# A change to a kernel

A Trainium2 kernel in Tile. Each change is traced through the code before it is run; then its result is given, and at the end why.

## The inputs

The reference program's inputs, by name, type and shape:

~~~text
L0_attn_x: float32 [4, 2048, 256]
L0_attn_qkv_w: float32 [256, 768]
L0_attn_qkv_b: float32 [768]
L0_attn_out_w: float32 [256, 256]
L0_attn_out_b: float32 [256]
L0_ffn_gate_w: float32 [16, 256]
L0_ffn_gate_bias: float32 [16]
L0_ffn_w1: float32 [16, 192, 256]
L0_ffn_w2: float32 [16, 256, 192]
L0_ffn_w3: float32 [16, 192, 256]
L0_ffn_ws1: float32 [192, 256]
L0_ffn_ws2: float32 [256, 192]
L0_ffn_ws3: float32 [192, 256]
L0_c: float32 [4, 256]
L0_wmod: float32 [256, 1536]
~~~

## The kernel

This version passes the check below.

~~~python
from contextlib import ExitStack
import concourse.bass as bass
import concourse.tile as tile
from concourse import mybir
from concourse.masks import make_causal_mask, make_identity
from concourse._compat import with_exitstack
F32 = mybir.dt.float32
FR = mybir.dt.float32r
BF = mybir.dt.bfloat16
U32 = mybir.dt.uint32
I32 = mybir.dt.int32
AF = mybir.ActivationFunctionType
ALU = mybir.AluOpType
AX = mybir.AxisListType
P = 128
B, T, D = 4, 2048, 256
H, HD = 16, 16
NG = 4
BT = 512
NQ = T // BT
NB = B * NQ
E, I = 16, 192
EW = 2 * 2 * I + 2 * D
N = B * T
TT = 512
REG = N + TT
NT = (4 * N + E * (TT - 1)) // TT
VG = 4 * (HD + 1) + 16
SCALE = HD**-0.5
EPS = 1e-5
NEG = -1e30
class Background:
    def __init__(self):
        self.queue = []
        self.bank = 0
        self.pulled = 0
    def add(self, gen):
        self.queue.append(gen)
        if len(self.queue) == 1:
            self.ready()
    def ready(self):
        if self.queue:
            self.bank = next(self.queue[0])
    def pull(self, n=1, banks=99):
        used = 0
        while n > 0 and self.queue and used + self.bank <= banks:
            used += self.bank
            n -= 1
            self.pulled += 1
            try:
                self.bank = next(self.queue[0])
            except StopIteration:
                self.queue.pop(0)
                self.bank = 0
                self.ready()
        return used
    def drain(self, to=0):
        while len(self.queue) > to:
            self.pull(1)
@with_exitstack
def adaln_attention_moe(
    ctx: ExitStack,
    tc: tile.TileContext,
    x: bass.AP,
    qkv_w: bass.AP,
    qkv_b: bass.AP,
    out_w: bass.AP,
    out_b: bass.AP,
    gate_w: bass.AP,
    gate_bias: bass.AP,
    w_all: bass.AP,
    c: bass.AP,
    wmod: bass.AP,
    rope: bass.AP,
    before: bass.AP,
    small: bass.AP,
    out: bass.AP,
):
    nc = tc.nc
    PSUM = bass.MemoryType.PSUM
    const = ctx.enter_context(tc.tile_pool(name="const", bufs=1))
    dram = ctx.enter_context(tc.tile_pool(name="dram", bufs=1, space=bass.MemoryType.DRAM))
    ident = const.tile([P, P], F32, name="ident")
    make_identity(nc, ident)
    mhalf = const.tile([P, 4], F32, name="mhalf")
    nc.vector.memset(mhalf, -0.5)
    cT = const.tile([P, 2, B], F32, name="cT")
    nc.sync.dma_start(cT, c)
    gwT = const.tile([P, 2, E], F32, name="gwT")
    nc.sync.dma_start(gwT, gate_w)
    gbias = const.tile([P, E], F32, name="gbias")
    nc.sync.dma_start(gbias, gate_bias.partition_broadcast(P))
    bef = const.tile([P, E, E], F32, name="bef")
    nc.sync.dma_start(bef, before.partition_broadcast(P))
    sml = const.tile([P, 3, E], F32, name="sml")
    nc.sync.dma_start(sml, small.partition_broadcast(P))
    befb = const.tile([P, E, E], BF, name="befb")
    nc.vector.tensor_copy(befb, bef)
    iota, first, steps = (sml[:, k, :] for k in range(3))
    iota_p = const.tile([P, 1], F32, name="iota_p")
    nc.gpsimd.iota(iota_p, [[0, 1]], base=0, channel_multiplier=1, allow_small_or_imprecise_dtypes=True)
    earlier = const.tile([P, P], BF, name="earlier")
    nc.gpsimd.memset(earlier, 1.0)
    nc.gpsimd.affine_select(
        out=earlier, in_=earlier, compare_op=ALU.is_gt, fill=0.0, base=0,
        pattern=[[1, P]], channel_multiplier=-1,
    )
    ones = const.tile([P, P], BF, name="ones")
    nc.vector.memset(ones, 1.0)
    xs = dram.tile([E * REG, D], F32, name="xs")
    yd = dram.tile([NT * TT, D], F32, name="yd")
    with tc.tile_pool(name="zero", bufs=1) as zp:
        zeros = zp.tile([P, TT // P * D], F32, name="zeros")
        nc.vector.memset(zeros, 0.0)
        for e in range(E):
            nc.scalar.dma_start(
                xs[e * REG : e * REG + TT, :].rearrange("(p t) d -> p (t d)", p=P), zeros
            )
    mod = const.tile([P, 4, B], F32, name="mod")
    def gate(pool, g, name):
        sign = pool.tile(list(g.shape), F32, name=f"sign{name}")
        nc.vector.tensor_scalar(sign, g, 0.0, 2.0, ALU.is_ge, ALU.mult)
        nc.vector.tensor_scalar_add(sign, sign, -1.0)
        mag = pool.tile(list(g.shape), F32, name=f"mag{name}")
        nc.vector.tensor_scalar_mul(mag, g, -1.0)
        nc.vector.tensor_max(mag, mag, g)
        nc.vector.tensor_scalar_max(mag, mag, 0.25)
        nc.vector.tensor_mul(g, sign, mag)
    with tc.tile_pool(name="modw", bufs=1) as mw, tc.tile_pool(
        name="modp", bufs=1, space=PSUM
    ) as mp:
        wm = mw.tile([P, 2, 6 * D], F32, name="wm")
        nc.sync.dma_start(wm, wmod.rearrange("(k p) n -> p k n", p=P))
        sg = mw.tile([P, 2, B], F32, name="sg")
        nc.scalar.activation(sg, cT, AF.Sigmoid)
        nc.vector.tensor_mul(sg, sg, cT)
        pm = mp.tile([P, 4, B], F32, name="pm")
        for m in range(4):
            for k in range(2):
                nc.tensor.matmul(
                    pm[:, m, :],
                    lhsT=wm[:, k, m * P : (m + 1) * P],
                    rhs=sg[:, k, :],
                    start=(k == 0),
                    stop=(k == 1),
                )
        nc.vector.tensor_copy(mod, pm)
        nc.vector.tensor_scalar_add(mod[:, 2:4, :], mod[:, 2:4, :], 1.0)
        rows = mw.tile([B, 4, D], F32, name="rows")
        for m in range(4):
            pr = mp.tile([B, D], F32, name=f"pr{m}")
            for k in range(2):
                nc.tensor.matmul(
                    pr,
                    lhsT=sg[:, k, :],
                    rhs=wm[:, k, (2 + m) * D : (3 + m) * D],
                    start=(k == 0),
                    stop=(k == 1),
                )
            nc.vector.tensor_copy(rows[:, m, :], pr)
        nc.vector.tensor_scalar_add(rows[:, 2, :], rows[:, 2, :], 1.0)
        gate(mw, rows[:, 0, :], "a")
        gate(mw, rows[:, 3, :], "b")
        rowd = dram.tile([B, 4 * D], F32, name="rowd")
        nc.sync.dma_start(rowd, rows.rearrange("b m d -> b (m d)"))
    x1d = [dram.tile([P, 4 * D], F32, name=f"x1d{n}") for n in range(NB)]
    hTd = [dram.tile([P, 2 * BT], F32, name=f"hTd{n}") for n in range(NB)]
    rowx = const.tile([P, NB, 4, 4], U32, name="rowx")
    wts = const.tile([P, NB, 4, 4], F32, name="wts")
    run = const.tile([P, E], F32, name="run")
    nc.vector.tensor_copy(run, first)
    between = const.tile([1, 1], F32, name="between")
    def normalise(xb, pools, xn=None):
        mv = pools.tile([P, 4, 2], F32, tag="mv", name="mv")
        for t in range(4):
            st = pools.tile([P, 6], F32, tag="bst", name="bst")
            nc.vector.bn_stats(st, xb[:, t, :])
            nc.vector.bn_aggr(mv[:, t, :], st)
        yield 0
        rs = pools.tile([P, 4], F32, tag="rs", name="rs")
        nc.vector.tensor_scalar_add(rs, mv[:, :, 1], EPS)
        nc.gpsimd.tensor_tensor(rs, rs, mhalf, ALU.pow)
        yield 0
        if xn is None:
            xn = pools.tile([P, 4, D], F32, tag="xn", name="xn", bufs=1)
        for t in range(4):
            nc.vector.tensor_scalar(
                xn[:, t, :], xb[:, t, :], mv[:, t, 0:1], rs[:, t : t + 1], ALU.subtract, ALU.mult
            )
        return xn
    def transposed(rows, to, pools, psum, tag, evict):
        hT = pools.tile([P, 2, BT], F32, tag=to, name=to, bufs=1)
        for k in range(2):
            if k:
                yield 1
            pt = psum.tile([P, BT], F32, tag=tag, name="pt")
            for t in range(4):
                nc.tensor.transpose(
                    pt[:, t * P : (t + 1) * P], rows[:, t, k * P : (k + 1) * P], ident
                )
            evict(hT[:, k, :], pt, k)
        return hT
    def route(lg, tp):
        sc = tp.tile([P, 4, E], F32, tag="sc", name="sc")
        nc.scalar.activation(sc, lg, AF.Exp, scale=-1.0)
        yield 0
        nc.vector.tensor_scalar_add(sc, sc, 1.0)
        nc.vector.reciprocal(sc, sc)
        sb = tp.tile([P, 4, E], F32, tag="sb", name="sb")
        nc.vector.tensor_add(sb, sc, gbias.unsqueeze(1).to_broadcast([P, 4, E]))
        sg = sb.rearrange("p t (g e) -> p (t g) e", e=4)
        prs = tp.tile([P, 16, 6], F32, tag="prs", name="prs", bufs=1)
        nc.vector.tensor_add(prs[:, :, 0:3], sg[:, :, 0:3], sg[:, :, 1:4])
        nc.vector.tensor_add(prs[:, :, 3:5], sg[:, :, 0:2], sg[:, :, 2:4])
        nc.vector.tensor_add(prs[:, :, 5:6], sg[:, :, 0:1], sg[:, :, 3:4])
        gs = tp.tile([P, 4, 4], F32, tag="gs", name="gs")
        nc.vector.tensor_reduce(gs.rearrange("p t g -> p (t g)"), prs, AX.X, ALU.max)
        yield 0
        def ranks(v, k, allowed):
            full = [P, 4, k, k]
            other = v.unsqueeze(2).to_broadcast(full)
            own = v.unsqueeze(3).to_broadcast(full)
            eng = nc.gpsimd if k == E else nc.vector
            gt = tp.tile(full, BF, tag=f"gt{k}", name=f"gt{k}", bufs=1)
            nc.vector.tensor_tensor(gt, other, own, ALU.is_gt)
            eq = tp.tile(full, BF, tag=f"eq{k}", name=f"eq{k}", bufs=1)
            nc.vector.tensor_tensor(eq, other, own, ALU.is_equal)
            if k == E:
                yield 0
            eng.tensor_tensor(
                eq, eq, befb[:, :k, :k].unsqueeze(1).to_broadcast(full), ALU.mult
            )
            if k == E:
                yield 0
            eng.tensor_tensor(gt, gt, eq, ALU.add)
            if k == E:
                yield 0
            if allowed is not None:
                eng.tensor_tensor(gt, gt, allowed.unsqueeze(2).to_broadcast(full), ALU.mult)
            if k == E:
                yield 0
                yield 0
            rk = tp.tile([P, 4, k], F32, tag=f"rk{k}", name=f"rk{k}")
            nc.vector.tensor_reduce(rk, gt, AX.X, ALU.add)
            return rk
        rg = yield from ranks(gs, 4, None)
        am = tp.tile([P, 4, E], BF, tag="am", name="am")
        nc.vector.tensor_scalar(
            am.rearrange("p t (g e) -> p (t g) e", e=4),
            rg.rearrange("p t g -> p (t g)").unsqueeze(2).to_broadcast([P, 16, 4]),
            2.0,
            None,
            ALU.is_lt,
        )
        yield 0
        re = yield from ranks(sb, E, am)
        yield 0
        ch = tp.tile([P, 4, E], F32, tag="ch", name="ch")
        nc.vector.scalar_tensor_tensor(ch, re, 4.0, am, ALU.is_lt, ALU.mult)
        w = tp.tile([P, 4, E], F32, tag="w", name="w")
        nc.vector.tensor_mul(w, ch, sc)
        den = tp.tile([P, 4], F32, tag="den", name="den")
        nc.vector.tensor_reduce(den, w, AX.X, ALU.add)
        nc.vector.tensor_scalar_add(den, den, 1e-20)
        nc.vector.reciprocal(den, den)
        nc.vector.tensor_mul(w, w, den.unsqueeze(2).to_broadcast([P, 4, E]))
        nc.vector.tensor_scalar_mul(w, w, 2.5)
        yield 0
        return re, ch, w
    modbs = [None]
    def send(n, xp, tp, psum, tag):
        yield 0
        xb = xp.tile([P, 4, D], F32, tag="xs", name="xb")
        nc.sync.dma_start(xb.rearrange("p t d -> p (t d)"), x1d[n])
        for _ in range(3):
            yield 0
        if n % NQ == 0:
            modb = tp.tile([P, 2, D], F32, tag="modb", name="modb", bufs=1)
            nc.sync.dma_start(
                modb.rearrange("p m d -> p (m d)"), rowd[n // NQ, D : 3 * D].partition_broadcast(P)
            )
            modbs[0] = modb
        h = yield from normalise(xb, tp, xb)
        yield 0
        for m, op in ((1, ALU.mult), (0, ALU.add)):
            for t in (slice(0, 2), slice(2, 4)):
                nc.gpsimd.tensor_tensor(
                    h[:, t], h[:, t], modbs[0][:, m, :].unsqueeze(1).to_broadcast([P, 2, D]), op
                )
                yield 0
        yield 1
        def evict(to, pt, k):
            nc.scalar.copy(to, pt)
        hT = yield from transposed(h, "hT2", tp, psum, tag, evict)
        nc.sync.dma_start(hTd[n], hT.rearrange("p k t -> p (k t)"))
        yield 0
        yield 1
        lg = psum.tile([P, 4, E], F32, tag=tag, name="lg")
        for t in range(4):
            for k in range(2):
                nc.tensor.matmul(
                    lg[:, t, :],
                    lhsT=hT[:, k, t * P : (t + 1) * P],
                    rhs=gwT[:, k, :],
                    start=(k == 0),
                    stop=(k == 1),
                )
        re, ch, w = yield from route(lg, tp)
        chb = tp.tile([P, 4, E], BF, tag="chb", name="chb")
        nc.vector.tensor_copy(chb, ch)
        yield 0
        yield 1
        pk = psum.tile([P, 2, 4, E], F32, tag=tag, name="pk")
        for k, m in enumerate((earlier, ones)):
            nc.tensor.matmul(
                pk[:, k].rearrange("p t e -> p (t e)"),
                lhsT=m,
                rhs=chb.rearrange("p t e -> p (t e)"),
                start=True,
                stop=True,
            )
        pos = tp.tile([P, 4, E], F32, tag="pos", name="pos")
        for t in range(4):
            nc.vector.tensor_add(pos[:, t, :], pk[:, 0, t, :], run)
            nc.vector.tensor_add(run, run, pk[:, 1, t, :])
        full = [P, 4, 4, E]
        sel = tp.tile(full, F32, tag="sel", name="sel", bufs=1)
        nc.vector.tensor_tensor(
            sel,
            re.unsqueeze(2).to_broadcast(full),
            iota[:, :4].unsqueeze(1).unsqueeze(3).to_broadcast(full),
            ALU.is_equal,
        )
        nc.vector.tensor_mul(sel, sel, ch.unsqueeze(2).to_broadcast(full))
        yield 0
        for of, to in ((pos, rowx), (w, wts)):
            each = tp.tile(full, F32, tag="each", name="each", bufs=1)
            nc.vector.tensor_mul(each, sel, of.unsqueeze(2).to_broadcast(full))
            got = tp.tile([P, 4, 4], F32, tag="got", name="got", bufs=1)
            nc.vector.tensor_reduce(got, each, AX.X, ALU.add)
            nc.vector.tensor_copy(to[:, n], got)
        yield 0
        for t in range(4):
            for j in range(4):
                s_ = nc.gpsimd.indirect_dma_start(
                    out=xs[:, :],
                    out_offset=bass.IndirectOffsetOnAxis(ap=rowx[:, n, t, j : j + 1], axis=0),
                    in_=h[:, t, :],
                    in_offset=None,
                )
                tc.declare_no_dep(s_.ins, group="rows", reason="rows are distinct")
                tc.add_to_no_dep_group("rows", s_.ins)
                nc.gpsimd.memset(between, 0.0)
                if (t, j) != (3, 3):
                    yield 0
    qd = [dram.tile([2 * NG * P, BT], F32, name=f"qd{n}") for n in range(NB)]
    kd = [dram.tile([2 * NG * P, BT], F32, name=f"kd{n}") for n in range(NB)]
    vd = [dram.tile([P, NG, 4, VG], F32, name=f"vd{n}") for n in range(NB)]
    with ExitStack() as actx:
        acst = actx.enter_context(tc.tile_pool(name="acst", bufs=1))
        kvp = actx.enter_context(tc.tile_pool(name="kv", bufs=3))
        xp = actx.enter_context(tc.tile_pool(name="xa", bufs=1))
        tp = actx.enter_context(tc.tile_pool(name="ta", bufs=2))
        ep = actx.enter_context(tc.tile_pool(name="ea", bufs=5))
        psp = actx.enter_context(tc.tile_pool(name="ps", bufs=3, space=PSUM))
        pop = actx.enter_context(tc.tile_pool(name="po", bufs=1, space=PSUM))
        wps = actx.enter_context(tc.tile_pool(name="wps", bufs=1, space=PSUM))
        EN = mybir.EngineType
        actx.enter_context(tc.manual_schedule(engines={EN.PE, EN.Activation, EN.DVE, EN.Pool}))
        idb = acst.tile([P, P], BF, name="idb")
        nc.vector.tensor_copy(idb, ident)
        mask = acst.tile([P, 4, P], BF, name="mask")
        make_causal_mask(nc, mask[:, 0, :], NEG)
        for t in range(1, 4):
            nc.vector.tensor_copy(mask[:, t, :], mask[:, 0, :])
        pick = acst.tile([P, P], FR, name="pick")
        nc.vector.memset(pick.bitcast(F32), 0.0)
        for j in range(4):
            nc.vector.memset(pick[32 * j : 32 * j + 2, :].bitcast(F32), 1.0)
        wqkv = acst.tile([P, 2, 3 * D], F32, name="wqkv")
        nc.sync.dma_start(wqkv, qkv_w.rearrange("(k p) n -> p k n", p=P))
        bqkv = acst.tile([P, 3 * D], F32, name="bqkv")
        nc.sync.dma_start(bqkv, qkv_b.partition_broadcast(P))
        wo = acst.tile([P, 2, D], F32, name="wo")
        nc.sync.dma_start(wo, out_w)
        ob = acst.tile([P, D], F32, name="ob")
        nc.sync.dma_start(ob, out_b.partition_broadcast(P))
        rp = acst.tile([P, T // P, 2, 2, HD // 2], F32, name="rp")
        nc.sync.dma_start(rp, rope)
        mparts, mbs = [], []
        for n in range(2):
            t_ = acst.tile([P, 4, 4, 2 + NQ], F32, name=f"mparts{n}")
            nc.gpsimd.memset(t_, NEG)
            mparts.append(t_)
            t_ = acst.tile([P, 4, P], FR, name=f"mb{n}")
            nc.gpsimd.memset(t_.bitcast(F32), 0.0)
            mbs.append(t_)
        va_new = acst.tile([P, NG, 4, VG], F32, name="va")
        vh = va_new[:, :, :, : 4 * (HD + 1)].rearrange("p g t (h e) -> p g t h e", e=HD + 1)
        nc.gpsimd.memset(va_new, 0.0)
        for g in range(NG):
            nc.gpsimd.memset(vh[:, g, :, :, 0:1], 1.0)
        def prologue(n):
            b, qb = divmod(n, NQ)
            yield 0
            xb = xp.tile([P, 4, D], F32, tag="xp", name="xb")
            nc.sync.dma_start(xb, x[n * BT : (n + 1) * BT, :].rearrange("(t p) d -> p t d", p=P))
            for _ in range(3):
                yield 0
            xn = yield from normalise(xb, tp)
            yield 1
            def evict(to, pt, k):
                nc.scalar.activation(
                    to,
                    pt,
                    AF.Identity,
                    bias=mod[:, k, b : b + 1],
                    scale=mod[:, 2 + k, b : b + 1],
                )
            hT = yield from transposed(xn, "hT", tp, wps, "w", evict)
            high = tp.tile([P, 4, BT], FR, tag="high", name="high", bufs=1)
            low = tp.tile([P, 4, BT], FR, tag="low", name="low", bufs=1)
            rest = None
            def lower(cols, whole):
                nc.gpsimd.tensor_tensor(
                    low[:, :, cols], whole, high[:, :, cols].bitcast(F32), ALU.subtract
                )
            for t in range(4):
                lT = [hT[:, k, t * P : (t + 1) * P] for k in range(2)]
                yield 1
                pq = wps.tile([P, BT], F32, tag="w", name="pq")
                for k in range(2):
                    nc.tensor.matmul(
                        pq, lhsT=lT[k], rhs=wqkv[:, k, : 2 * D], start=(k == 0), stop=(k == 1)
                    )
                qk = tp.tile([P, 2 * D], F32, tag="qk", name="qk", bufs=1)
                nc.vector.tensor_add(qk, pq, bqkv[:, : 2 * D])
                yield 0
                if rest is not None:
                    lower(*rest)
                yield 1
                pv = wps.tile([P, D], F32, tag="w", name="pv")
                for k in range(2):
                    nc.tensor.matmul(
                        pv, lhsT=lT[k], rhs=wqkv[:, k, 2 * D :], start=(k == 0), stop=(k == 1)
                    )
                nc.vector.tensor_add(
                    vh[:, :, t, :, 1:],
                    pv.rearrange("p (g h e) -> p g h e", g=NG, e=HD),
                    bqkv[:, 2 * D :].rearrange("p (g h e) -> p g h e", g=NG, e=HD),
                )
                parts = qk.rearrange("p (h e two) -> p h e two", e=HD // 2, two=2)
                full = [P, 2 * H, 2, HD // 2]
                prod = []
                for s in range(2):
                    yield 0
                    r_ = tp.tile(full, F32, tag=f"r{s}", name=f"r{s}", bufs=1)
                    nc.gpsimd.tensor_tensor(
                        r_,
                        parts[:, :, :, s].unsqueeze(2).to_broadcast(full),
                        rp[:, qb * 4 + t, s].unsqueeze(1).to_broadcast(full),
                        ALU.mult,
                    )
                    prod.append(r_.rearrange("p h a e -> p h (a e)"))
                xr = prod[0]
                yield 0
                nc.gpsimd.tensor_tensor(xr, xr, prod[1], ALU.add)
                yield 0
                yield 1
                pt = wps.tile([P, 4, P], F32, tag="w", name="ptq")
                for c_ in range(4):
                    nc.tensor.transpose(
                        pt[:, c_, :],
                        xr[:, 8 * c_ : 8 * c_ + 8, :].rearrange("p h d -> p (h d)"),
                        ident,
                    )
                cols = slice(t * P, (t + 1) * P)
                nc.scalar.copy(high[:, :, cols], pt)
                whole = tp.tile([P, 4, P], F32, tag="whole", name="whole", bufs=1)
                nc.scalar.copy(whole, pt)
                rest = (cols, whole)
            yield 0
            lower(*rest)
            for c_ in range(4):
                yield 0
                to = (qd, kd)[c_ // 2][n].rearrange("(h part d) t -> part h d t", part=4, d=HD)
                to = to[:, 8 * (c_ % 2) : 8 * (c_ % 2) + 8]
                for part in range(4):
                    of = (high, low, *((high, low) if c_ < 2 else (low, high)))[part]
                    nc.sync.dma_start(to[part], of[:, c_, :].bitcast(F32))
            nc.sync.dma_start(vd[n], va_new)
        qts, kts, vas = {}, {}, {}
        def pairs(rows, g):
            return rows[2 * g * P : (2 * g + 2) * P, :].rearrange("(q p) t -> p q t", p=P)
        def load(i):
            n, g = divmod(i, NG)
            b, qb = divmod(n, NQ)
            qt = kvp.tile([P, 2, BT], FR, tag="qt", name="qt")
            nc.sync.dma_start(qt.bitcast(F32), pairs(qd[n], g))
            kt = kvp.tile([P, 2, T], FR, tag="kt", name="kt")
            va = kvp.tile([P, T // P, VG], F32, tag="vg", name="vg")
            for kb in range(qb + 1):
                m = b * NQ + kb
                nc.sync.dma_start(
                    kt[:, :, kb * BT : (kb + 1) * BT].bitcast(F32), pairs(kd[m], g)
                )
                nc.sync.dma_start(va[:, 4 * kb : 4 * kb + 4, :], vd[m][:, g])
            qts[i], kts[i], vas[i] = qt, kt, va
        mts = {}
        def row_max(i):
            n, g = divmod(i, NG)
            qb = n % NQ
            qt, kt = qts[i], kts[i]
            parts = mparts[i % 2]
            for q in range(2):
                def scores(ps, t, key, width, to, stop=True):
                    for half in range(2):
                        rows = slice(64 * half, 64 * half + 64)
                        nc.tensor.matmul(
                            ps[:, half, to : to + width],
                            lhsT=qt[rows, q, t * P : (t + 1) * P],
                            rhs=kt[rows, q, key : key + width],
                            start=True,
                            stop=stop,
                            skip_group_check=True,
                        )
                def best(ps, to, width):
                    nc.vector.tensor_reduce(to, ps[:, :, :width], AX.X, ALU.max)
                mine = parts[:, 2 * q : 2 * q + 2]
                for kb in range(qb):
                    for t in range(4):
                        yield 0
                        ps = psp.tile([P, 2, BT], F32, tag="s", name="ps")
                        scores(ps, t, kb * BT, BT, 0)
                        best(ps, mine[:, :, t, 2 + kb], BT)
                yield 0
                ps = psp.tile([P, 2, BT], F32, tag="s", name="ps")
                for t in range(4):
                    scores(ps, t, qb * BT + t * P, P, t * P, stop=False)
                for half in range(2):
                    nc.tensor.matmul(
                        ps[:, half, :],
                        lhsT=idb,
                        rhs=mask.rearrange("p t k -> p (t k)"),
                        start=False,
                        stop=True,
                        skip_group_check=True,
                    )
                nc.vector.tensor_reduce(
                    mine[:, :, :, 0],
                    ps.rearrange("p h (t k) -> p h t k", k=P),
                    AX.X,
                    ALU.max,
                )
                for t in range(1, 4):
                    yield 0
                    ps = psp.tile([P, 2, BT], F32, tag="s", name="ps")
                    scores(ps, t, qb * BT, t * P, 0)
                    best(ps, mine[:, :, t, 1], t * P)
            yield 0
            negm = tp.tile([P, 2, 2, 4], F32, tag="negm", name="negm")
            nc.vector.tensor_reduce(
                negm.rearrange("p q h t -> p (q h) t"),
                parts[:, :, :, : 2 + qb],
                AX.X,
                ALU.max,
                negate=True,
            )
            mb = mbs[i % 2].rearrange("p t (h q e) -> p q h t e", h=2, q=2)
            for q in range(2):
                nc.vector.tensor_copy(mb[:, q, :, :, 0], negm[:, q])
                nc.vector.tensor_sub(mb[:, q, :, :, 1], negm[:, q], mb[:, q, :, :, 0].bitcast(F32))
            yield 1
            pm = wps.tile([P, BT], F32, tag="w", name="pmx")
            for t in range(4):
                nc.tensor.transpose(
                    pm[:, t * P : (t + 1) * P], mbs[i % 2][:, t, :].bitcast(F32), ident
                )
            mt = tp.tile([P, BT], FR, tag="mt", name="mt")
            nc.scalar.copy(mt, pm)
            mts[i] = mt
        def max_pieces(i):
            return 8 * (i // NG % NQ + 1)
        atoks = {}
        def divided(i, osb):
            n, g = divmod(i, NG)
            yield 1
            if g == 0:
                while n and n - 1 not in turned:
                    ends.pull(1)
                atoks[n] = tp.tile([P, 4, D], F32, tag="atok", name="atok", bufs=1)
            pt = wps.tile([P, 4, P], F32, tag="w", name="pot")
            for t in range(4):
                nc.tensor.transpose(pt[:, t, :], osb[:, t * P : (t + 1) * P], ident)
            each = pt.rearrange("p t (j e) -> p t j e", e=32)
            rl = tp.tile([P, 4, 4], F32, tag="rl", name="rl")
            nc.vector.reciprocal(rl, each[:, :, :, 0])
            nc.vector.tensor_tensor(
                atoks[n][:, :, 64 * g : 64 * g + 64].rearrange("p t (j e) -> p t j e", e=HD),
                each[:, :, :, 1 : HD + 1],
                rl.unsqueeze(3).to_broadcast([P, 4, 4, HD]),
                ALU.mult,
            )
            if g == NG - 1:
                ends.add(finish(n))
        turned, gates = set(), {}
        def finish(n):
            b = n // NQ
            yield 0
            if n % NQ == 0:
                garow = tp.tile([P, 2 * H, 2, HD // 2], F32, tag="r1", name="garow", bufs=1)
                garow = garow.rearrange("p h a e -> p (h a e)")[:, :D]
                nc.sync.dma_start(garow, rowd[b, :D].partition_broadcast(P))
                wog = tp.tile([P, 2, D], F32, tag="wog", name="wog", bufs=1)
                nc.gpsimd.tensor_tensor(
                    wog, wo, garow.unsqueeze(1).to_broadcast([P, 2, D]), ALU.mult
                )
                obg = tp.tile([P, D], F32, tag="obg", name="obg", bufs=1)
                nc.gpsimd.tensor_tensor(obg, ob, garow, ALU.mult)
                gates[0] = (wog, obg)
            wog, obg = gates[0]
            xb = xp.tile([P, 4, D], F32, tag="xf", name="xb")
            nc.sync.dma_start(xb, x[n * BT : (n + 1) * BT, :].rearrange("(t p) d -> p t d", p=P))
            yield 1
            def evict(to, pt, k):
                nc.scalar.copy(to, pt)
            aT = yield from transposed(atoks.pop(n), "aT", tp, wps, "w", evict)
            turned.add(n)
            halves = (slice(0, 2), slice(2, 4))
            for t in halves:
                yield 0
                nc.gpsimd.tensor_tensor(
                    xb[:, t], xb[:, t], obg.unsqueeze(1).to_broadcast([P, 2, D]), ALU.add
                )
            for t2 in range(2):
                yield 1
                ps = wps.tile([P, 2, D], F32, tag="w", name="pj")
                for t in range(2):
                    at = (2 * t2 + t) * P
                    for k in range(2):
                        nc.tensor.matmul(
                            ps[:, t, :],
                            lhsT=aT[:, k, at : at + P],
                            rhs=wog[:, k, :],
                            start=(k == 0),
                            stop=(k == 1),
                        )
                nc.vector.tensor_add(xb[:, halves[t2]], xb[:, halves[t2]], ps)
            nc.sync.dma_start(x1d[n], xb.rearrange("p t d -> p (t d)"))
            after.add(send(n, xp, tp, wps, "w"))
        ahead, maxes, over = Background(), Background(), Background()
        ends, after = Background(), Background()
        ahead.add(prologue(0))
        ahead.drain()
        PIECES = ahead.pulled
        ahead.pulled = 0
        load(0)
        load(1)
        maxes.add(row_max(0))
        maxes.drain()
        for n in range(1, NB):
            ahead.add(prologue(n))
        marks = [(0, 0), (8, 1), (30, 2), (70, 3), (126, 4.7), (160, 6), (320, 10), (480, 14), (540, 15)]
        def due(at):
            for (a0, v0), (a1, v1) in zip(marks, marks[1:]):
                if at <= a1:
                    return int(-(-PIECES * (v0 + (v1 - v0) * (at - a0) / (a1 - a0)) // 1))
            return PIECES * marks[-1][1]
        def weigh(step):
            i, k_, nkt, off, es, va, po = step
            if po is None:
                po = pop.tile([P, BT], F32, tag="po", name="po")
            for j in range(4):
                nc.tensor.matmul(
                    po[32 * j : 32 * j + 32, off:],
                    lhsT=va[:, k_, j * (HD + 1) : j * (HD + 1) + 32],
                    rhs=es[j // 2][:, j % 2, off:],
                    start=(k_ == 0),
                    stop=(k_ == nkt - 1),
                )
            if k_ == nkt - 1:
                osb = tp.tile([P, BT], F32, tag="osb", name="osb", bufs=1)
                nc.scalar.copy(osb, po)
                over.add(divided(i, osb))
            return po
        at = owed = 0
        for i in range(NB * NG):
            n, g = divmod(i, NG)
            b, qb = divmod(n, NQ)
            nkt = 4 * (qb + 1)
            if i + 2 < NB * NG:
                m = (i + 2) // NG
                ahead.pull(m * PIECES - ahead.pulled)
                load(i + 2)
            offs = [max(0, k_ - 4 * qb) * P for k_ in range(nkt)]
            share = [2.0 - off / BT for off in offs[: nkt - 2]]
            left = max_pieces(i + 1) if i + 1 < NB * NG else 0
            if left:
                maxes.add(row_max(i + 1))
            drawn = 0
            def draw(upto):
                nonlocal drawn
                want = min(left, -(-left * upto // sum(share)))
                maxes.pull(int(want - drawn))
                drawn = max(drawn, int(want))
            qt, kt, va, mt = qts.pop(i), kts.pop(i), vas.pop(i), mts.pop(i)
            po = held = None
            for k_, off in enumerate(offs):
                width = BT - off
                es = [ep.tile([P, 2, BT], F32, tag="e", name="e") for q in range(2)]
                sts = [psp.tile([P, 2, BT], F32, tag="s", name="st") for q in range(2)]
                for q in range(2):
                    for h_ in range(2):
                        rows = slice(64 * h_ + 32 * q, 64 * h_ + 32 * q + 32)
                        nc.tensor.matmul(
                            sts[q][:, h_, off:], lhsT=pick[rows, :], rhs=mt[rows, off:],
                            start=True, stop=False,
                        )
                for q in range(2):
                    for h_ in range(2):
                        rows = slice(64 * h_, 64 * h_ + 64)
                        nc.tensor.matmul(
                            sts[q][:, h_, off:],
                            lhsT=kt[rows, q, k_ * P : (k_ + 1) * P],
                            rhs=qt[rows, q, off:],
                            start=False,
                            stop=True,
                        )
                for q in range(2):
                    nc.scalar.activation(
                        es[q][:, :, off:], sts[q][:, :, off:], AF.Exp, scale=SCALE
                    )
                    if k_ >= 4 * qb:
                        nc.gpsimd.affine_select(
                            out=es[q][:, :, off : off + P],
                            in_=es[q][:, :, off : off + P],
                            compare_op=ALU.is_ge,
                            fill=0.0,
                            base=0,
                            pattern=[[0, 2], [1, P]],
                            channel_multiplier=-1,
                        )
                draw(sum(share[:k_]) + (share[k_] / 2 if k_ < nkt - 2 else 0))
                if held is not None:
                    po = weigh(held)
                draw(sum(share[: k_ + 1]))
                held = (i, k_, nkt, off, es, va, po)
                at += 1
                if k_ == nkt - 2:
                    maxes.pull(1)
                if k_ == nkt - 1:
                    maxes.drain()
                    weigh(held)
                    continue
                banks = 1
                banks -= over.pull(1, banks)
                banks -= ends.pull(2, banks)
                behind = due(at) - ahead.pulled
                banks -= ahead.pull(behind, banks + (behind > 4))
                owed = min(owed + 1.4, 4) if after.queue else 0
                had = after.pulled
                after.pull(int(owed), max(banks, 0))
                owed -= after.pulled - had
        for rest in (over, ends, after):
            rest.drain()
    wp = ctx.enter_context(tc.tile_pool(name="wexp", bufs=3))
    xp = ctx.enter_context(tc.tile_pool(name="xm", bufs=3))
    tp = ctx.enter_context(tc.tile_pool(name="tm", bufs=2))
    hp = ctx.enter_context(tc.tile_pool(name="hm", bufs=3))
    gup = ctx.enter_context(tc.tile_pool(name="gu", bufs=4, space=PSUM))
    yps = ctx.enter_context(tc.tile_pool(name="yps", bufs=1, space=PSUM))
    tps = ctx.enter_context(tc.tile_pool(name="tps", bufs=1, space=PSUM))
    def small_tile(name, shape):
        return tp.tile(shape, F32, name=name, bufs=1)
    nrow = small_tile("nrow", [P, E])
    nc.vector.tensor_sub(nrow, run, first)
    more = small_tile("more", [P, E, E])
    nc.vector.tensor_tensor(
        more,
        nrow.unsqueeze(2).to_broadcast([P, E, E]),
        steps.unsqueeze(1).to_broadcast([P, E, E]),
        ALU.is_gt,
    )
    ntile = small_tile("ntile", [P, E])
    nc.vector.tensor_reduce(ntile, more, AX.X, ALU.add)
    nc.vector.tensor_mul(more, bef, ntile.unsqueeze(1).to_broadcast([P, E, E]))
    upto = small_tile("upto", [P, E])
    nc.vector.tensor_reduce(upto, more, AX.X, ALU.add)
    nc.vector.tensor_add(upto, upto, ntile)
    shift = small_tile("shift", [P, E])
    nc.vector.scalar_tensor_tensor(shift, upto, float(TT), run, ALU.mult, ALU.subtract)
    leap = small_tile("leap", [P, E])
    nc.vector.tensor_sub(leap[:, 1:], shift[:, 1:], shift[:, : E - 1])
    at = small_tile("at", [P, 1])
    nc.vector.tensor_scalar_add(at, upto[:, E - 1 : E], -1.0)
    nc.vector.tensor_tensor(at, at, iota_p, ALU.min)
    past = small_tile("past", [P, E])
    nc.vector.tensor_scalar(past, upto, at, None, ALU.is_le)
    tab = small_tile("tab", [P, 2])
    nc.vector.tensor_reduce(tab[:, 0:1], past, AX.X, ALU.add)
    mine = small_tile("mine", [P, E])
    nc.vector.tensor_scalar(mine, iota, tab[:, 0:1], None, ALU.is_equal)
    into = small_tile("into", [P, E])
    nc.vector.tensor_scalar(into, shift, -1.0, None, ALU.mult)
    nc.vector.tensor_mul(into, into, mine)
    nc.vector.tensor_reduce(tab[:, 1:2], into, AX.X, ALU.add)
    nc.vector.scalar_tensor_tensor(tab[:, 1:2], at, float(TT), tab[:, 1:2], ALU.mult, ALU.add)
    tabi = tp.tile([P, 2], I32, name="tabi", bufs=1)
    nc.vector.tensor_copy(tabi, tab)
    tabd = dram.tile([P, 2], I32, name="tabd")
    nc.sync.dma_start(tabd, tabi)
    table = tp.tile([1, 2 * P], I32, name="table", bufs=1)
    nc.sync.dma_start(table, tabd.rearrange("p c -> (p c)").unsqueeze(0))
    wts_, xts, xTs = {}, {}, {}
    issued = []
    def entry(i, k, high):
        with ExitStack() as s_:
            if issued:
                s_.enter_context(tc.issue_after(issued[-1].ins))
            return nc.sync.value_load(
                table[0:1, 2 * i + k : 2 * i + k + 1], min_val=0, max_val=high
            )
    def load(i):
        e = entry(i, 0, E - 1)
        wt = wp.tile([P, EW], F32, tag="wt", name="wt")
        nc.sync.dma_start(wt, w_all[bass.ds(e, 1), :, :].rearrange("o p n -> (o p) n"))
        r = entry(i, 1, E * REG - TT)
        xt = xp.tile([P, TT // P, D], F32, tag="xt", name="xt")
        d_ = nc.sync.dma_start(
            xt.rearrange("p t d -> p (t d)"),
            xs[bass.ds(r, TT), :].rearrange("(p t) d -> p (t d)", p=P),
        )
        issued.append(d_)
        wts_[i], xts[i] = wt, xt
    def turn(i):
        xt = xts.pop(i)
        xT = tp.tile([P, 2, TT], F32, tag="xT", name="xT")
        for k in range(2):
            pt = tps.tile([P, TT], F32, tag=f"t{k}", name="ptx")
            for t in range(TT // P):
                nc.tensor.transpose(
                    pt[:, t * P : (t + 1) * P], xt[:, t, k * P : (k + 1) * P], ident
                )
            if k:
                nc.vector.tensor_copy(xT[:, k, :], pt)
            else:
                nc.scalar.copy(xT[:, k, :], pt)
        xTs[i] = xT
    def gate_up(wt, xT, cols):
        ps = gup.tile([P, TT], F32, tag="gu", name="gu")
        for k in range(2):
            nc.tensor.matmul(
                ps,
                lhsT=wt[:, k * 2 * I + cols : k * 2 * I + cols + P],
                rhs=xT[:, k, :],
                start=(k == 0),
                stop=(k == 1),
            )
        return ps
    def silu_mul(to, g, u):
        nc.scalar.activation(to, g, AF.Sigmoid)
        nc.vector.tensor_mul(to, to, g)
        nc.vector.tensor_mul(to, to, u)
    def inner_a(wt, xT):
        g, u = gate_up(wt, xT, 0), gate_up(wt, xT, P)
        ha = hp.tile([P, TT], F32, tag="ha", name="ha")
        silu_mul(ha, g, u)
        return ha
    def inner_b(wt, xT):
        gu = gate_up(wt, xT, 2 * P)
        hb = hp.tile([64, TT], F32, tag="hb", name="hb")
        silu_mul(hb, gu[:64, :], gu[64:, :])
        return hb
    def outer(wt, ha, hb, t2):
        ps = yps.tile([P, 2, D], F32, tag=f"y{t2}", name=f"y{t2}")
        for t in range(2):
            at_ = (2 * t2 + t) * P
            nc.tensor.matmul(
                ps[:, t, :],
                lhsT=ha[:, at_ : at_ + P],
                rhs=wt[:, 4 * I : 4 * I + D],
                start=True,
                stop=False,
            )
            nc.tensor.matmul(
                ps[:, t, :],
                lhsT=hb[:, at_ : at_ + P],
                rhs=wt[:64, 4 * I + D : 4 * I + 2 * D],
                start=False,
                stop=True,
            )
        return ps
    def give(i, ha, hb):
        yt = hp.tile([P, TT // P, D], F32, tag="yt", name="yt")
        for t2 in range(2):
            ps = outer(wts_[i], ha, hb, t2)
            if t2:
                nc.vector.tensor_copy(yt[:, 2:, :], ps)
            else:
                nc.scalar.copy(yt[:, :2, :], ps)
        nc.sync.dma_start(
            yd[i * TT : (i + 1) * TT, :].rearrange("(p t) d -> p (t d)", p=P),
            yt.rearrange("p t d -> p (t d)"),
        )
    load(0)
    load(1)
    turn(0)
    held = None
    for i in range(NT + 1):
        if i < NT:
            ha = inner_a(wts_[i], xTs[i])
        if held is not None:
            give(*held)
            wts_.pop(i - 1)
        if i < NT:
            if i + 2 < NT:
                load(i + 2)
            hb = inner_b(wts_[i], xTs.pop(i))
            if i + 1 < NT:
                turn(i + 1)
            held = (i, ha, hb)
    rowf = tp.tile([P, NB * 16], F32, name="rowf", bufs=1)
    nc.vector.tensor_copy(rowf, rowx.rearrange("p n t j -> p (n t j)"))
    there = tp.tile([P, NB * 16], F32, name="there", bufs=1)
    nc.vector.tensor_scalar(there, rowf, shift[:, 0:1], None, ALU.add)
    for e in range(1, E):
        step = tp.tile([P, NB * 16], F32, tag="step", name="step")
        nc.vector.tensor_scalar(step, rowf, float(e * REG), leap[:, e : e + 1], ALU.is_ge, ALU.mult)
        nc.vector.tensor_add(there, there, step)
    rowy = tp.tile([P, NB, 4, 4], U32, name="rowy", bufs=1)
    nc.vector.tensor_copy(rowy.rearrange("p n t j -> p (n t j)"), there)
    wsh = wp.tile([P, EW], F32, tag="wt", name="wsh")
    nc.sync.dma_start(wsh, w_all[E])
    for n in range(NB):
        if n % NQ == 0:
            gb = tp.tile([P, D], F32, tag="gb", name="gb")
            nc.sync.dma_start(gb, rowd[n // NQ, 3 * D :].partition_broadcast(P))
        hT = xp.tile([P, 2, BT], F32, tag="hTs", name="hTs")
        nc.sync.dma_start(hT.rearrange("p k t -> p (k t)"), hTd[n])
        xb = xp.tile([P, 4, D], F32, tag="xb", name="xm")
        nc.sync.dma_start(xb.rearrange("p t d -> p (t d)"), x1d[n])
        yg = xp.tile([P, 4, 4, D], F32, tag="yg", name="yg", bufs=2)
        for t in range(4):
            for j in range(4):
                nc.gpsimd.indirect_dma_start(
                    out=yg[:, t, j, :],
                    out_offset=None,
                    in_=yd[:, :],
                    in_offset=bass.IndirectOffsetOnAxis(ap=rowy[:, n, t, j : j + 1], axis=0),
                )
        ha, hb = inner_a(wsh, hT), inner_b(wsh, hT)
        acc = tp.tile([P, 4, D], F32, tag="acc", name="acc")
        for t2 in range(2):
            ps = outer(wsh, ha, hb, t2)
            for t in (2 * t2, 2 * t2 + 1):
                for j in range(4):
                    nc.vector.scalar_tensor_tensor(
                        acc[:, t, :],
                        yg[:, t, j, :],
                        wts[:, n, t, j : j + 1],
                        acc[:, t, :] if j else ps[:, t % 2, :],
                        ALU.mult,
                        ALU.add,
                    )
        nc.vector.tensor_mul(acc, acc, gb.unsqueeze(1).to_broadcast([P, 4, D]))
        nc.vector.tensor_add(acc, acc, xb)
        nc.sync.dma_start(out[n * BT : (n + 1) * BT, :].rearrange("(t p) d -> p t d", p=P), acc)
def _rope():
    import numpy as np
    inv = np.float32(1.0) / np.float32(10000.0) ** (
        np.arange(0, HD, 2, dtype=np.float32) / np.float32(HD)
    )
    freqs = np.arange(T, dtype=np.float32)[:, None] * inv[None, :]
    both = np.concatenate([np.sin(freqs), np.cos(freqs)], axis=-1)
    sin, cos = both[:, ::2], both[:, 1::2]
    tab = np.stack([np.stack([cos, sin], 1), np.stack([-sin, cos], 1)], 1)
    return np.ascontiguousarray(tab.reshape(T // P, P, 2, 2, HD // 2).transpose(1, 0, 2, 3, 4))
def kernel(**inputs):
    import numpy as np
    import concourse.bacc as bacc
    from concourse.bass_utils import run_bass_kernel_spmd
    v = {k[3:]: np.asarray(a) for k, a in inputs.items()}
    def rows_on_partitions(a):
        return a.reshape(-1, P, a.shape[-1]).transpose(1, 0, 2)
    def packed(w1, w3, w2):
        w1, w3 = rows_on_partitions(w1.T), rows_on_partitions(w3.T)
        w2 = np.concatenate([w2.T, np.zeros((64, D), np.float32)])
        up = np.concatenate([w1[..., :P], w3[..., :P], w1[..., P:], w3[..., P:]], axis=2)
        return np.concatenate(
            [up.reshape(P, -1), rows_on_partitions(w2).reshape(P, -1)], axis=1
        )
    experts = [packed(*(v[f"ffn_w{i}"][e] for i in (1, 3, 2))) for e in range(E)]
    experts.append(packed(*(v[f"ffn_ws{i}"] for i in (1, 3, 2))))
    before = np.tril(np.ones((E, E), np.float32), -1)
    n_ = np.arange(E, dtype=np.float32)
    small = np.stack([n_, n_ * REG + TT, n_ * TT])
    arrays = {
        "x": v["attn_x"].reshape(B * T, D),
        "qkv_w": v["attn_qkv_w"],
        "qkv_b": v["attn_qkv_b"],
        "out_w": rows_on_partitions(v["attn_out_w"]),
        "out_b": v["attn_out_b"],
        "gate_w": rows_on_partitions(v["ffn_gate_w"].T),
        "gate_bias": v["ffn_gate_bias"],
        "w_all": np.stack(experts),
        "c": rows_on_partitions(v["c"].T),
        "wmod": v["wmod"],
        "rope": _rope(),
        "before": before,
        "small": small,
    }
    arrays = {f"in_{k}": np.ascontiguousarray(a) for k, a in arrays.items()}
    nc = bacc.Bacc("TRN2", target_bir_lowering=False, num_devices=1)
    args = [
        nc.dram_tensor(k, a.shape, mybir.dt.from_np(a.dtype), kind="ExternalInput").ap()
        for k, a in arrays.items()
    ]
    args.append(nc.dram_tensor("out", (B * T, D), F32, kind="ExternalOutput").ap())
    with tile.TileContext(nc) as tc:
        adaln_attention_moe(tc, *args)
    r = run_bass_kernel_spmd(nc, [arrays], core_ids=[0])
    return r.results[0]["out"].reshape(B, T, D)
~~~

## The check

Each version is built for the chip and then run in the instruction-level simulator with its race detector on. The run must end, and the outputs must be finite and agree with the reference within bounds. A version can fail by a data race, a semaphore race, a deadlock, NaN or inf, wrong values, a read of memory that it has not written, or a refusal by the build. The simulator fills memory that was never written with NaN and refuses most reads of bytes that still belong to an earlier tile. Tile gives a tile its slot at its first write; tiles of one tag take their slots in the order in which the code first writes them, while other ready work may be reordered; a deadlock over slots is found when the kernel is built.

## Change 1, to the kernel above

~~~diff
--- before.py
+++ after.py
@@ -513,14 +513,14 @@
             qt, kt = qts[i], kts[i]
             parts = mparts[i % 2]
             for q in range(2):
-                def scores(ps, t, key, width, to, stop=True):
+                def scores(ps, t, key, width, to, start=True, stop=True):
                     for half in range(2):
                         rows = slice(64 * half, 64 * half + 64)
                         nc.tensor.matmul(
                             ps[:, half, to : to + width],
                             lhsT=qt[rows, q, t * P : (t + 1) * P],
                             rhs=kt[rows, q, key : key + width],
-                            start=True,
+                            start=start,
                             stop=stop,
                             skip_group_check=True,
                         )
@@ -535,17 +535,17 @@
                         best(ps, mine[:, :, t, 2 + kb], BT)
                 yield 0
                 ps = psp.tile([P, 2, BT], F32, tag="s", name="ps")
-                for t in range(4):
-                    scores(ps, t, qb * BT + t * P, P, t * P, stop=False)
                 for half in range(2):
                     nc.tensor.matmul(
                         ps[:, half, :],
                         lhsT=idb,
                         rhs=mask.rearrange("p t k -> p (t k)"),
-                        start=False,
-                        stop=True,
+                        start=True,
+                        stop=False,
                         skip_group_check=True,
                     )
+                for t in range(4):
+                    scores(ps, t, qb * BT + t * P, P, t * P, start=False, stop=(t == 3))
                 nc.vector.tensor_reduce(
                     mine[:, :, :, 0],
                     ps.rearrange("p h (t k) -> p h t k", k=P),
@@ -868,36 +868,41 @@
         return ha
     def inner_b(wt, xT):
         gu = gate_up(wt, xT, 2 * P)
-        hb = hp.tile([64, TT], F32, tag="hb", name="hb")
-        silu_mul(hb, gu[:64, :], gu[64:, :])
+        hb = hp.tile([P, TT // 2], F32, tag="hb", name="hb")
+        for half in range(2):
+            cols = slice(half * TT // 2, (half + 1) * TT // 2)
+            silu_mul(hb[64 * half : 64 * half + 64, :], gu[:64, cols], gu[64:, cols])
         return hb
-    def outer(wt, ha, hb, t2):
-        ps = yps.tile([P, 2, D], F32, tag=f"y{t2}", name=f"y{t2}")
+    def outer(wt, ha, hb):
+        pss = [yps.tile([P, 2, D], F32, tag=f"y{half}", name=f"y{half}") for half in range(2)]
+        for half in range(2):
+            for t in range(2):
+                at_ = (2 * half + t) * P
+                nc.tensor.matmul(
+                    pss[half][:, t, :],
+                    lhsT=ha[:, at_ : at_ + P],
+                    rhs=wt[:, 4 * I : 4 * I + D],
+                    start=(t == 0),
+                    stop=False,
+                    skip_group_check=True,
+                )
         for t in range(2):
-            at_ = (2 * t2 + t) * P
-            nc.tensor.matmul(
-                ps[:, t, :],
-                lhsT=ha[:, at_ : at_ + P],
-                rhs=wt[:, 4 * I : 4 * I + D],
-                start=True,
-                stop=False,
-            )
-            nc.tensor.matmul(
-                ps[:, t, :],
-                lhsT=hb[:, at_ : at_ + P],
-                rhs=wt[:64, 4 * I + D : 4 * I + 2 * D],
-                start=False,
-                stop=True,
-            )
-        return ps
+            for half in range(2):
+                rows = slice(64 * half, 64 * half + 64)
+                nc.tensor.matmul(
+                    pss[half][:, t, :],
+                    lhsT=hb[rows, t * P : (t + 1) * P],
+                    rhs=wt[rows, 4 * I + D : 4 * I + 2 * D],
+                    start=False,
+                    stop=(t == 1),
+                    skip_group_check=True,
+                )
+        return pss
     def give(i, ha, hb):
         yt = hp.tile([P, TT // P, D], F32, tag="yt", name="yt")
-        for t2 in range(2):
-            ps = outer(wts_[i], ha, hb, t2)
-            if t2:
-                nc.vector.tensor_copy(yt[:, 2:, :], ps)
-            else:
-                nc.scalar.copy(yt[:, :2, :], ps)
+        pss = outer(wts_[i], ha, hb)
+        nc.scalar.copy(yt[:, :2, :], pss[0])
+        nc.vector.tensor_copy(yt[:, 2:, :], pss[1])
         nc.sync.dma_start(
             yd[i * TT : (i + 1) * TT, :].rearrange("(p t) d -> p (t d)", p=P),
             yt.rearrange("p t d -> p (t d)"),
@@ -950,8 +955,9 @@
                 )
         ha, hb = inner_a(wsh, hT), inner_b(wsh, hT)
         acc = tp.tile([P, 4, D], F32, tag="acc", name="acc")
+        pss = outer(wsh, ha, hb)
         for t2 in range(2):
-            ps = outer(wsh, ha, hb, t2)
+            ps = pss[t2]
             for t in (2 * t2, 2 * t2 + 1):
                 for j in range(4):
                     nc.vector.scalar_tensor_tensor(
@@ -984,7 +990,7 @@
         return a.reshape(-1, P, a.shape[-1]).transpose(1, 0, 2)
     def packed(w1, w3, w2):
         w1, w3 = rows_on_partitions(w1.T), rows_on_partitions(w3.T)
-        w2 = np.concatenate([w2.T, np.zeros((64, D), np.float32)])
+        w2 = np.concatenate([w2.T, w2.T[P:]])
         up = np.concatenate([w1[..., :P], w3[..., :P], w1[..., P:], w3[..., P:]], axis=2)
         return np.concatenate(
             [up.reshape(P, -1), rows_on_partitions(w2).reshape(P, -1)], axis=1
~~~

### Trace

1. Hunks, in order.
- `scores` in `row_max` gains `start=True` as a default and passes `start=start`. Operands are unchanged.
- Diagonal block of `row_max`: the two mask matmuls (`idb`, `mask`) now come first with `start=True, stop=False`. The eight score matmuls follow with `start=False, stop=(t == 3)`. Buffer: one "s" tile `[P, 2, BT]` F32, two banks.
- `inner_b`: `hb` goes from `[64, 512]` to `[P, 256]`, tag "hb", written in two halves from `gu`.
- `outer`: both y tiles (tags y0, y1, one bank each) are produced in one call, with `start=(t == 0)` and `hb` used at rows 0-63 and 64-127.
- `give` and the shared-expert loop take the pair `pss`.
- `packed`: rows 192-255 of the padded w2 become a copy of `w2.T[P:]` instead of zeros.

2. Diagonal block, bits. `ps[:, half, :]` is 512 fp32 = 2048 bytes, exactly one bank. The mask matmul for half 0 has M = 128 and N = 512 with start, so it clears the bank's bits, overwrites all 512 columns and sets every bit in four quadrants. Score t=0 then writes columns 0..127 with `start=False`, bits set, and adds. t=1 adds at 128..255, t=2 at 256..383, t=3 at 384..511. Half 1 does the same in the other bank. No later start clears anything. Result: q·k + mask everywhere.

3. Did the old order give the same sum? The old scores each had `start=True`, and the Trainium skill's PSUM page says that clears bits over the whole 2 KiB bank. After t=3 the bits of columns 0..383 were clear, so the mask with `start=False` overwrote those scores. The old maximum there came from the mask alone. The new one is the true causal maximum. The maximum only shifts the exponent: numerator and denominator both come from `es` with the same `mt`. With the true maximum the best key gives about exp(0), so `po` column 0 of each head is at least about 1 and `reciprocal` is safe. A masked entry is about -1e30, finite. The change does not harm the softmax.

4. Other calls to `scores`: `scores(ps, t, kb * BT, BT, 0)` and `scores(ps, t, qb * BT, t * P, 0)` use the defaults start=True, stop=True, as before. The diagonal call passes both by keyword. Positional arguments stay ps, t, key, width, to.

5. Is anything wrong with columns 0..383 being read when their last matmul had `stop=False`? Every matmul here carries `skip_group_check=True`, and the PSUM page says `last_mm` has no observable effect. The reduce comes after all ten matmuls in code order and overlaps all their bytes, so it waits for them. Whether the simulator keeps a separate stop rule is not shown, and the verdict does not rest on one.

6. Row tiles in one bank. Half 0 scores use rows 0-63 and bank 0; half 1 scores use rows 64-127 and bank 1. The mask matmul uses all rows, so it overlaps either half. Two disjoint row tiles never target one bank. The attention section runs under `manual_schedule` with PE listed, so the mask stays in front.

7. `inner_b`. half=0: cols 0..255, output `hb[0:64]`; half=1: `slice(256, 512)`, output `hb[64:128]`. Inputs `gu[:64, cols]` and `gu[64:, cols]` are [64, 256], as is the output. The sigmoid reads PSUM partition 0 and writes SBUF partition 64. Start 64 with 64 partitions stays within 128. The passing code already moved partitions this way, with `gu[64:]` entering an operation whose output starts at 0. The multiply takes `to` (SBUF, start 64) and `g` (PSUM, start 0). That is one PSUM input and one SBUF input, so neither the one-PSUM-input limit nor the two-SBUF-quadrant hazard applies. All 128×256 elements of `hb` are written before use.

8. Can ScalarE's half=1 read of `gu` meet VectorE's half=0 read in the same bank? Such read pairs collide on the chip. Tile serialises same-bank accesses by two engines within a tensor, which orders them. This closes.

9. `packed`. `w2.T` is [192, 256] and `w2.T[128:]` is [64, 256], so the concatenation is [256, 256] as before. `rows_on_partitions` puts row 128+p in block 1 at partition p. Partitions 0-63 hold w2 rows 128..191, and 64-127 hold the same rows. `EW` = 768 + 512 = 1280 still matches. `wt[64:128, 4*I + D : 4*I + 2*D]` is thus the right weight.

10. `outer`, token indices. half=1, t=0: ha columns start at 256; `hb[64:128, 0:128]` holds tokens 256..383. half=1, t=1: 384 against `hb[64:128, 128:256]` = tokens 384..511. half=0 gives 0 and 128. All match. K = 64 with both operands starting at the same partition gives row tile 0 or 64, which is legal.

11. `outer`, bits. For y0: ha t=0 with start clears the bank and writes columns 0..255. ha t=1 with `start=False` finds clear bits at 256..511 and overwrites. Then hb t=0 adds at 0..255 and hb t=1 adds at 256..511. y1 is the same. Nothing with start follows, so no partial sum is lost.

12. Could ha t=1 be issued before ha t=0? They touch different bytes, and t=1 relies on the clear. Both need the same `ha`, `wt` and y slot, and the one earlier in the code has the higher priority. Tile also gives two TensorE instructions on one bank queue order. An early hb t=0 depends by bytes on ha t=0, so the clear precedes it as well. Closed.

13. Concurrency in `outer`: hb half=0 (rows 0-63) targets y0 and half=1 (rows 64-127) targets y1. Different row tiles always have different banks, since the tags y0 and y1 are separate tiles. The skill's row-tile collision does not arise.

14. y0 is first written before y1 in every call; with one buffer each, call i+1 waits for the two copies of call i, which wait for no matmul after call i's. In the shared loop the VectorE chain for y0 and y1 follows both, and no matmul of that call waits on it. `hb` shrinks from 2048 to 1024 bytes a slot, so space does not grow. `give` copies y0 on ScalarE and y1 on VectorE, from different banks.

15. Weighing. No fault was found. The riskiest new access is the ha t=1 matmul with `start=False`, closed by `start=(t == 0)` into the same bank just before it. Next is the diagonal read whose last writes for t<3 lack stop, covered by `skip_group_check=True`. The forecast is a pass.

Verdict before the run: it passes the check (chance of passing: 88 in 100).

### Result

The version passed the check.

## Why change 1 passed

A near version failed with a data race:

~~~text
PsumBankConflict: PSUM bank conflict (core 0): PE WRITE(ps_481) and the earlier PE WRITE(ps_481) both use PSUM bank 0, partitions 0-31, and nothing orders them: the earlier instruction is PE instruction #58 and engine PE is only synchronized with PE instructions through #52. PSUM collision: two Tensor Engine matmuls from different row tiles (stationary operands at SBUF partitions 0 and 64, tiling mode 64x128) write the same PSUM bank quadrant (partitions 0-127 and 0-127) without ordering. The PE array runs different row tiles of one tiling mode concurrently; on trn2 this is NRT error 1004 (PSUM_COLLISION) at 4 or more fp32 columns per matmul and silently wrong sums at 1-2 columns.
[cut]
~~~

From that version to this one:

~~~diff
--- before.py
+++ after.py
@@ -536,15 +536,13 @@
                 yield 0
                 ps = psp.tile([P, 2, BT], F32, tag="s", name="ps")
-                for k in range(2):
-                    for half in range(2):
-                        rows = slice(64 * (half ^ k), 64 * (half ^ k) + 64)
-                        nc.tensor.matmul(
-                            ps[:, half, :],
-                            lhsT=idb[rows, :],
-                            rhs=mask[rows].rearrange("p t k -> p (t k)"),
-                            start=(k == 0),
-                            stop=False,
-                            skip_group_check=True,
-                        )
+                for half in range(2):
+                    nc.tensor.matmul(
+                        ps[:, half, :],
+                        lhsT=idb,
+                        rhs=mask.rearrange("p t k -> p (t k)"),
+                        start=True,
+                        stop=False,
+                        skip_group_check=True,
+                    )
                 for t in range(4):
                     scores(ps, t, qb * BT + t * P, P, t * P, start=False, stop=(t == 3))
~~~

The easiest place to break is the diagonal block of `row_max`, where mask and scores accumulate in the same banks. Each `ps[:, half, :]` fills one 2 KiB bank. The mask matmul with `lhsT=idb` uses all 128 rows and `start=True`, so it clears the bits once and sets them on all 512 columns. The eight score matmuls with `start=False` then add. In `scores`, `rows = slice(64 * half, 64 * half + 64)` keeps rows 0-63 on the bank of half 0 and rows 64-127 on the bank of half 1.

The near version split the mask with `rows = slice(64 * (half ^ k), 64 * (half ^ k) + 64)`. For half 0 that gives rows 0-63 at k=0 and rows 64-127 at k=1, both into `ps[:, 0, :]`. The message reports that: stationary operands at partitions 0 and 64, mode 64x128, bank 0. The pair is likely k=0 against k=1 of half 0; k=1 against a score at rows 0-63 has the same form.

The deciding rule is in the message and the Trainium skill's PSUM page: row tiles of one tiling mode may run together and must not write one bank quadrant unordered. `outer` keeps it too, since `hb[rows]` at 0 writes y0 and at 64 writes y1. There, `start=(t == 0)` clears each y bank once.

The trace in hindsight. The forecast was right. Steps 6 and 13 decided it: each row tile of 64 rows has its own bank, and the mask uses all rows. Steps 2 and 11 closed the accumulation bits. Recounted: 2 mask and 8 score matmuls make ten; one half is 2048 bytes; `hb` goes from 2048 to 1024 bytes a slot; `EW` is 1280; half 1 of `hb` covers tokens 256 to 511. The pass settles step 5's doubt about `stop=False` on t<3 for the simulator only; a chip was not run. Step 12 rests on scheduler priority and queue order for ha t=0 before ha t=1.

To carry over. When a matmul accumulation is split or reordered over 64-row operands, list for each PSUM bank quadrant the start partitions of every `lhsT` that writes it: in one tiling mode, rows 0 and rows 64 must not both reach one bank quadrant without ordering. Check too that `start=True` does not clear the bank while a partial sum in it is still to be added to.
